# A change to a kernel

A Trainium2 kernel in Tile. Each change is traced through the code before it is run; then its result is given, and at the end why.

## The inputs

From the reference program:

~~~python
kernel_name = 'mk_decoder_preln_d2_seqx_r8_9a8519'
~~~

The reference program's inputs, by name, type and shape:

~~~text
x: float32 [16, 256, 128]
ctx_1024: float32 [16, 64, 128]
L0_attn_Wq: float32 [128, 1024]
L0_attn_Wk: float32 [128, 1024]
L0_attn_Wv: float32 [128, 1024]
L0_attn_Wo: float32 [1024, 128]
L0_attn_bo: float32 [128]
L0_xattn_W_lin: float32 [256, 128]
L0_xattn_b_lin: float32 [128]
L0_xattn_W_gate: float32 [256, 128]
L0_xattn_b_gate: float32 [128]
L0_ffn_ln_gamma: float32 [128]
L0_ffn_ln_beta: float32 [128]
L0_ffn_router_w: float32 [128, 8]
L0_ffn_gate_up_w: float32 [8, 128, 1024]
L0_ffn_down_w: float32 [8, 512, 128]
L0_ffn_shared_gate_up_w: float32 [128, 256]
L0_ffn_shared_down_w: float32 [128, 128]
L1_attn_qkv_w: float32 [384, 128]
L1_attn_qkv_b: float32 [384]
L1_attn_out_w: float32 [128, 128]
L1_attn_out_b: float32 [128]
L1_xattn_w_q: float32 [128, 128]
L1_xattn_w_kv: float32 [256, 128]
L1_xattn_w_out: float32 [128, 128]
L1_xattn_b_out: float32 [128]
L1_ffn_gate_w: float32 [128, 8]
L1_ffn_wg: float32 [8, 128, 64]
L1_ffn_wu: float32 [8, 128, 64]
L1_ffn_wd: float32 [8, 64, 128]
L1_ffn_sg: float32 [128, 128]
L1_ffn_su: float32 [128, 128]
L1_ffn_sd: float32 [128, 128]
~~~

## The kernel

This version passes the check below. Parts that the changes do not touch are left out, as marked.

~~~python
import math
from contextlib import ExitStack
import concourse.bass as bass
import concourse.tile as tile
from concourse import mybir
from concourse.masks import make_identity
from concourse._compat import with_exitstack
F32 = mybir.dt.float32
I32 = mybir.dt.int32
AF = mybir.ActivationFunctionType
ALU = mybir.AluOpType
AX = mybir.AxisListType
# ... lines 13 to 24 left out
EARLY_C = 6
EARLY = -(-(2 * CH * EARLY_C - E * (P - 1)) // P)
# ... lines 27 to 44 left out
def kernel_body(ctx: ExitStack, tc: tile.TileContext, a: dict, out: bass.AP):
# ... lines 46 to 163 left out
    slots = ctx.enter_context(tc.tile_pool(name="slots", bufs=1))
# ... lines 165 to 170 left out
    with ExitStack() as ph:
# ... lines 172 to 240 left out
        ps_m = ph.enter_context(tc.tile_pool(name="ps_m0", bufs=3, space=PSUM))
# ... lines 242 to 329 left out
        def scores(u):
# ... lines 331 to 333 left out
            heads = (2 * pair, 2 * pair + 1)
            for h in heads:
# ... lines 336 to 338 left out
            ):
                for h in heads:
# ... lines 341 to 346 left out
        def greatest(u, i):
            b, h = u[0], 2 * u[1] + i
            ps = ps_of.pop((b, h))
            pr = pr_of[b, h] = pp.tile([P, 3 * P], F32, tag="pr", name=f"p0_{b}_{h}")
            nm = nm_of[b, h] = small.tile([P, 2], F32, tag="nm0", name=f"nm0_{b}_{h}", bufs=8)
            for it, cols in PARTS:
                nc.vector.tensor_tensor_reduce(
                    out=pr[:, cols], in0=ps[:, cols],
                    in1=strip[:, h, P : 2 * P] if it == 0 else strip[:, h, :],
                    scale=1.0, scalar=3e38, op0=ALU.add, op1=ALU.min,
                    accum_out=nm[:, it : it + 1],
                )
        def exponentials(u, i):
            b, h = u[0], 2 * u[1] + i
            pr, nm = pr_of[b, h], nm_of.pop((b, h))
            sm = sm_of[b, h] = small.tile([P, 2], F32, tag="sm0", name=f"sm0_{b}_{h}", bufs=8)
            for it, cols in PARTS:
                nc.scalar.activation(
                    pr[:, cols], pr[:, cols], AF.Exp, bias=nm[:, it : it + 1], scale=-1.0,
                    accum_out=sm[:, it : it + 1],
                )
# ... lines 368 to 410 left out
        before = wpool.tile([P, P], F32, tag="before", name="before")
        first = wpool.tile([P, E], F32, tag="first", name="first")
        chosen = fp.tile([P, 2, NT, E], F32, tag="chosen", name="chosen")
        slot = fp.tile([P, 2, NT], F32, tag="slot", name="slot")
# ... lines 415 to 418 left out
        tiles = fp.tile([P, EARLY, E], F32, tag="tiles", name="tiles")
# ... lines 420 to 466 left out
        def front_pieces(c):
# ... lines 468 to 482 left out
            def mm_scores():
                ps = psum("ax", (P, N))
                for k, b in enumerate(seqs):
# ... lines 486 to 502 left out
            def mm_ctxw():
                ps = psum("cw", (P, 2, D))
                for k, b in enumerate(seqs):
# ... lines 506 to 579 left out
                nc.scalar.activation(g["xT"], g.pop("tp"), AF.Identity, bias=bet, scale=gam)
            def mm_logits():
                ps = psum("pl", (P, TPC, E))
                for t in range(TPC):
                    nc.tensor.matmul(
                        ps[:, t, :], g["xT"][:, t * P : (t + 1) * P], rw0, start=True, stop=True
                    )
            def p_logits():
                nc.vector.tensor_copy(held("lg", (P, TPC, E)), g.pop("pl"))
                ts = slice(t0, t0 + TPC)
                g["choice"] = choice(
                    g["lg"], TPC, f"f0_{c}", chosen[:, 0, ts, :], chosen[:, 1, ts, :],
                    g["xn2"][:, :, D + 1],
                )
            def p_first():
                next(g["choice"])
            def p_second():
                oh1, oh2, dm = next(g["choice"])
                nc.vector.tensor_copy(gap[:, t0 : t0 + TPC], dm)
                held("oh", (P, TPC, E))
                nc.vector.tensor_tensor(g["oh"], oh1, oh2, ALU.add)
                for t in range(TPC):
                    nc.vector.tensor_tensor(
                        seen[:, t0 + t + 1, :], seen[:, t0 + t, :], g["oh"][:, t, :], ALU.add
                    )
            def mm_pos():
                ps = psum("pos", (P, TPC, E))
                nc.tensor.matmul(ps, before, g["oh"], start=True, stop=False)
                nc.tensor.matmul(
                    ps, ones, seen[:, t0 : t0 + TPC, :], start=False, stop=True
                )
            def p_pos():
                ts = slice(t0, t0 + TPC)
                row = held("row", (P, TPC, E))
                nc.vector.tensor_tensor(
                    row, g.pop("pos"), first.unsqueeze(1).to_broadcast([P, TPC, E]), ALU.add
                )
                for k in range(2):
                    at = held("at", (P, TPC, E), 2)
                    nc.vector.tensor_tensor(at, chosen[:, k, ts, :], row, ALU.mult)
                    nc.vector.tensor_reduce(slot[:, k, ts], at, AX.X, ALU.add)
                nc.vector.tensor_copy(slot_in[:, :, ts], slot[:, :, ts])
            def p_put(t):
                for k in range(2):
                    put = nc.gpsimd.indirect_dma_start(
                        out=rows_in,
                        out_offset=bass.IndirectOffsetOnAxis(
                            slot_in[:, k, t0 + t : t0 + t + 1], 0
                        ),
                        in_=g["xn2"][:, t, :], in_offset=None,
                    )
                    for other in puts:
                        tc.declare_no_dep(
                            put.ins, other.ins, reason="slots of tokens are all different"
                        )
                    puts.append(put)
            def mm_sgate():
                nc.tensor.matmul(
                    psum("sg", (P, CH)), sgu0[:, 0:P], g["xT"], start=True, stop=True
                )
            def p_sgate():
                gs = held("gs", (P, CH))
                nc.vector.tensor_scalar(gs, g.pop("sg"), -10.0, 10.0, ALU.max, ALU.min)
                th = held("pre", (P, 2 * TPC, D)).rearrange("p t d -> p (t d)")[:, 0:CH]
                g["th"] = th
                nc.scalar.activation(th, gs, AF.Tanh, scale=0.5)
            def mm_sup():
                nc.tensor.matmul(
                    psum("su", (P, CH)), sgu0[:, P:], g["xT"], start=True, stop=True
                )
            def p_sup():
                gs = g["gs"]
                nc.vector.scalar_tensor_tensor(gs, g["th"], 1.0, gs, ALU.add, ALU.mult)
                nc.vector.tensor_tensor(gs, gs, g.pop("su"), ALU.mult)
            def mm_sdown():
                ps = psum("sy", (P, TPC, D))
                for t in range(TPC):
                    nc.tensor.matmul(
                        ps[:, t, :], g["gs"][:, t * P : (t + 1) * P], sdn0,
                        start=True, stop=True,
# ... lines 660 to 669 stand in the diff
                (mm_ctxw, lambda: (p_ctxw(), p_square())),
                (None, p_norm),
                (None, p_exp),
                (mm_sums, p_sums),
                (mm_spread, p_spread),
                (mm_gate, p_gate),
                (None, p_mix1),
                (None, p_mix2),
                (None, p_mix3),
# ... lines 679 to 684 stand in the diff
                (None, p_first),
                (None, p_second),
                (mm_pos, p_pos),
            ]
            return [
                *first_part,
                (None, lambda: p_put(0)),
                (mm_sgate, lambda: (p_put(1), p_sgate())),
                (mm_sup, lambda: (p_put(2), p_sup())),
                (mm_sdown, lambda: (p_put(3), p_sdown())),
            ] if c < EARLY_C else [
                *first_part,
                (None, lambda: [p_put(t) for t in range(TPC)]),
                (mm_sgate, p_sgate),
                (mm_sup, p_sup),
                (mm_sdown, p_sdown),
            ]
        def new(what, shape):
            return fp.tile(list(shape), F32, tag=f"t_{what}", name=f"t_{what}")
        def mm_counts(tiles_seen):
            ps = tabled["ps"] = room["m"].tile(
                [P, E], F32, tag="m", name=f"counts_{tiles_seen}"
            )
            nc.tensor.matmul(ps, ones, seen[:, tiles_seen, :], start=True, stop=True)
        def tiles_of(what, less):
            cnt = new("cnt", (P, E))
            nc.vector.tensor_scalar(cnt, tabled.pop("ps"), -float(less), None, ALU.add)
            big = new("big", (P, E, T // P))
            nc.vector.tensor_tensor(
                big, cnt.unsqueeze(2).to_broadcast([P, E, T // P]), full, ALU.is_gt
            )
            num = tabled[what] = new(what, (P, E))
            nc.vector.tensor_reduce(num, big, AX.X, ALU.add)
        def starts_of(what, num):
            sq = new("sq", (P, E, E))
            nc.vector.tensor_tensor(
                sq, num.unsqueeze(1).to_broadcast([P, E, E]), lower, ALU.mult
            )
            start = tabled[what] = new(what, (P, E))
            nc.vector.tensor_reduce(start, sq, AX.X, ALU.add)
        def entries(tab, n, start, done):
            at = slice(0, EARLY) if done is None else slice(EARLY, NTILE)
            d = new("d", (1, E))
            if done is None:
                nc.vector.tensor_scalar(d, start[0:1, :], -float(P), None, ALU.mult)
            else:
                nc.vector.tensor_tensor(d, done[0:1, :], start[0:1, :], ALU.subtract)
                nc.vector.tensor_scalar(d, d, float(P), None, ALU.mult)
            dd = new("dd", (1, E))
            nc.vector.tensor_copy(dd[:, 0:1], d[:, 0:1])
            nc.vector.tensor_tensor(dd[:, 1:E], d[:, 1:E], d[:, 0 : E - 1], ALU.subtract)
            ge = new("ge", (P, EARLY, E))[:, 0:n, :]
            nc.vector.tensor_tensor(
                ge, tiles[:, 0:n, :], start.unsqueeze(1).to_broadcast([P, n, E]), ALU.is_ge
            )
            ex = new("ex", (P, EARLY))[:, 0:n]
            nc.vector.tensor_reduce(ex, ge, AX.X, ALU.add)
            nc.vector.tensor_scalar(etab[:, at], ex, -1.0, float(E + 1), ALU.mult, ALU.add)
            yield
            nc.vector.tensor_scalar(ex, ex, -1.0, None, ALU.add)
            ge, ex = ge[0:1], ex[0:1]
            nc.vector.tensor_tensor(
                ge, ge, dd.unsqueeze(1).to_broadcast([1, n, E]), ALU.mult
            )
            row = new("row", (1, EARLY))[:, 0:n]
            nc.vector.tensor_reduce(row, ge, AX.X, ALU.add)
            nc.vector.scalar_tensor_tensor(
                row, tiles[0:1, 0:n, 0], float(P), row, ALU.mult, ALU.add
            )
            nc.vector.scalar_tensor_tensor(row, ex, float(T), row, ALU.mult, ALU.add)
            nc.vector.tensor_copy(tab[:, 0, 0:n], ex)
            yield row
        def early_pieces():
            def table():
                tiles_of("num_a", P - 1)
                starts_of("start_a", tabled["num_a"])
            def table2():
                start = tabled["start_a"]
                row = list(entries(tab_a, EARLY, start, None))[-1]
                nc.vector.tensor_copy(tab_a[:, 1, :], row)
                done = tabled["done"] = new("done", (P, E))
                nc.vector.tensor_scalar(done, start, -1.0, float(EARLY), ALU.mult, ALU.add)
                nc.vector.tensor_scalar(done, done, 0.0, None, ALU.max)
                nc.vector.tensor_tensor(done, done, tabled["num_a"], ALU.min)
            return [(lambda: mm_counts(EARLY_C * TPC), table), (None, table2)]
        def late_pieces():
            def table():
                tiles_of("num_b", 0)
                left = new("left", (P, E))
                nc.vector.tensor_tensor(left, tabled["num_b"], tabled["done"], ALU.subtract)
                starts_of("start_b", left)
                tabled["left"] = left
            def table2():
                tabled["rows"] = entries(tab_b, LATE, tabled["start_b"], tabled["done"])
                next(tabled["rows"])
            def table3():
                row = next(tabled["rows"])
                total = new("total2", (1, 1))
                nc.vector.tensor_reduce(total, tabled["left"][0:1, :], AX.X, ALU.add)
                live = new("live", (1, LATE))
                nc.vector.tensor_scalar(live, tiles[0:1, 0:LATE, 0], total, None, ALU.is_lt)
                nc.vector.tensor_tensor(row, row, spare, ALU.subtract)
                nc.vector.tensor_tensor(row, row, live, ALU.mult)
                nc.vector.tensor_tensor(tab_b[:, 1, :], row, spare, ALU.add)
            return [(lambda: mm_counts(NT), table), (None, table2), (None, table3)]
        def both():
            e2 = new("e2", (P, NT))
            shares(gap, weight[:, 1, :], weight[:, 0, :], e2)
        ordered = {
            mybir.EngineType.PE, mybir.EngineType.DVE, mybir.EngineType.Activation
        }
        with tc.manual_schedule(engines=ordered):
            for t0 in (0, 2):
                stats(0, t0)
            normed(0, nc.vector)
            bias_strips()
            biased(0)
            turn(0)
            turned(0)
            for g in range(2):
                for which in range(2):
                    qk_mm(g, which)
                    qk_out(g, which)
            front_constants()
            units = [(b, p) for b in range(B) for p in range(NPAIR)]
            side = {}
            def plan(first, pieces):
                for k, piece in enumerate(pieces):
                    side.setdefault(first + k, []).append(piece)
            plan(17, [(lambda h=h: ctx_turn(h), lambda h=h: ctx_turned(h)) for h in range(2)])
            for c in range(NCHUNK):
# ... lines 816 to 822 stand in the diff
            for j in range(steps // 2):
                b, p = divmod(2 * j, NPAIR)
                def at(lag):
                    k = 2 * (j - lag)
                    return units[k : k + 2] if 0 <= k < len(units) else []
                heads = [(u, k) for u in at(0) for k in range(2)]
                before_them = [(u, k) for u in at(1) for k in range(2)]
                pieces = []
                if 2 * j + 4 < len(units):
                    for which in range(2):
                        key = (j + 2, which)
                        pieces.append(
                            (lambda key=key: qk_mm(*key), None, lambda key=key: qk_out(*key))
                        )
                if b < B and p in (2, 6):
                    for jt in range(2):
                        key = (b, p // 4, jt)
                        pieces.append(
                            (lambda key=key: v_mm(*key), lambda key=key: v_out(*key), None)
                        )
                if p == 4 and 1 <= b <= B:
                    pieces.append((lambda: y_mm(b - 1), lambda: y_out(b - 1), None))
                if p == 6 and b % 2 == 0 and b // 2 + 1 < NCHUNK:
                    c = b // 2 + 1
                    pieces.append((lambda: turn(c), None, lambda: turned(c)))
                more = [side.get(i, []) for i in (2 * j, 2 * j + 1)]
                def run(k, part):
                    for piece in more[k]:
                        if piece[part]:
                            piece[part]()
                for u in at(0):
                    scores(u)
                for mm, _, _ in pieces[0:2]:
                    mm()
                run(0, 0)
                for mm, _, _ in pieces[2:]:
                    mm()
                for u in at(2):
# ... lines 861 to 875 stand in the diff
                        out_v()
                for u in at(2)[0:1]:
                    values_out(u[0], u[1] // 2)
                for u, k in before_them:
                    flip(u, k)
                run(1, 0)
                for u, k in before_them:
                    flipped(u, k)
                if b % 2 == 0 and b // 2 + 1 < NCHUNK:
                    c = b // 2 + 1
                    if p in (0, 2):
                        stats(c, p)
                    elif p == 4:
                        normed(c)
                    else:
                        biased(c)
                run(1, 1)
    pending = []
    def later(pool, shape, src, tag):
        t = pool.tile(list(shape), F32, tag=tag, name=tag)
        pending.append((t, src))
        return t
    lpool = ctx.enter_context(tc.tile_pool(name="w_late", bufs=1))
    DH1 = D // H
    wq_u = lpool.tile([P, D], F32, tag="wq_u", name="wq_u")
    wk_u = lpool.tile([P, D], F32, tag="wk_u", name="wk_u")
    for dst, src in ((wk_u, "L1_xattn_wk"), (wq_u, "L1_xattn_wq")):
        for g in range(4):
            pending.append((
                dst[:, g * 32 : (g + 1) * 32].rearrange("p (r d) -> p r d", r=4),
                a[src][:, g, :].rearrange("p (r k) -> p r k", r=4)[:, :, 0:DH1],
            ))
    wvx = later(lpool, [P, D], a["L1_xattn_wv"], "wvx")
    wox = later(lpool, [P, D], a["L1_xattn_wo"], "wox")
    boxb = later(lpool, [P, D], row_of(a["L1_xattn_b_out"]), "boxb")
    I1 = 64
    rw1 = later(lpool, [P, E], a["L1_ffn_gate_w"], "rw1")
    wg1 = later(lpool, [P, E, I1], a["L1_ffn_wg"].rearrange("e h i -> h e i"), "wg1")
    wu1 = later(lpool, [P, E, I1], a["L1_ffn_wu"].rearrange("e h i -> h e i"), "wu1")
    wd1 = later(
        lpool, [P, E // 2, D],
        a["L1_ffn_wd"].rearrange("e i h -> (e i) h").rearrange("(c p) h -> p c h", p=P),
        "wd1",
    )
    sg1 = later(lpool, [P, P], a["L1_ffn_sg"], "sg1")
    su1 = later(lpool, [P, P], a["L1_ffn_su"], "su1")
    sd1 = later(lpool, [P, D], a["L1_ffn_sd"], "sd1")
    kT = lpool.tile([P, B * S], F32, tag="kT", name="kTx")
    vbd = lpool.tile([P, B, H // 2, 32], F32, tag="vbd", name="vbd")
    nc.gpsimd.memset(vbd, 0.0)
    hmask = lpool.tile([P, H], F32, tag="hmask", name="hmask")
    nc.gpsimd.memset(hmask, 1.0)
    nc.gpsimd.affine_select(
        hmask, hmask, [[-DH1, H]], ALU.is_ge, 0.0, base=0, channel_multiplier=1
    )
    nc.gpsimd.affine_select(
        hmask, hmask, [[DH1, H]], ALU.is_ge, 0.0, base=DH1 - 1, channel_multiplier=-1
    )
    rmask = lpool.tile([P, 4], F32, tag="rmask", name="rmask")
    def late_constants(psum_pool, ptag):
        nc.vector.tensor_reduce(
            rmask, hmask.rearrange("p (g r) -> p r g", g=4), AX.X, ALU.max
        )
        ps = psum_pool.tile([P, D], F32, tag=ptag, name="pmean")
        nc.tensor.matmul(ps, ones, wq_u, start=True, stop=True)
        nc.vector.scalar_tensor_tensor(wq_u, ps, -1.0 / D, wq_u, ALU.mult, ALU.add)
        for half in range(2):
            cols = slice(half * 512, (half + 1) * 512)
            ps = psum_pool.tile([P, 512], F32, tag=ptag, name=f"pkx_{half}")
            nc.tensor.matmul(ps, wk_u, ctxT[:, cols], start=True, stop=True)
            nc.scalar.copy(kT[:, cols], ps)
        yield
        for b4 in range(0, B, 4):
            ps = psum_pool.tile([P, 4, 4, 2, 2, DH1], F32, tag=ptag, name=f"pvx_{b4}")
            for k in range(4):
                b = b4 + k
                for u in range(2):
                    nc.tensor.matmul(
                        ps[u * S : (u + 1) * S, k].rearrange("p g m u d -> p (g m u d)"),
                        ctxT[:, b * S : (b + 1) * S], wvx, start=True, stop=True,
                    )
            vb = vbd[:, b4 : b4 + 4, :, :].rearrange("p b (g m) c -> p b g m c", m=2)
            for u in range(2):
                for m in range(2):
# ... lines 960 to 992 left out
    with ExitStack() as ph:
# ... lines 994 to 1029 left out
            at = wk3.tile([P, 1], F32, tag="at", name=f"at_{i}")
# ... lines 1031 to 1084 left out
        plan(steps + EARLY + 4, [(None, piece) for piece in strip_pieces()])
        plan(steps + NTILE, [(None, both)])
# ... lines 1087 to 1142 left out
    with ExitStack() as ph:
# ... lines 1144 to 1150 left out
        xnT, qk, oa, on, lnv = {}, {}, {}, {}, {}
# ... lines 1152 to 1234 left out
                on[b] = qkvp.tile([P, 2, H, DH1], F32, tag="on", name=f"on1_{b}")
# ... lines 1236 to 1243 left out
            ps = m_of["on", b] = ps_m.tile([P, 2, P], F32, tag="m", name=f"onT1_{b}")
# ... lines 1245 to 1272 left out
        def greatest(u, i):
            b, h = u[0], heads_of(u[1])[i][0]
            ps = ps_of.pop((b, h))
            pr = pr_of[b, h] = pp.tile([P, 2, N], F32, tag="pr", name=f"p1_{b}_{h}")
            nm = nm_of[b, h] = small.tile([P, 2], F32, tag="nm1", name=f"nm1_{b}_{h}", bufs=8)
            for it in range(2):
                nc.vector.tensor_tensor_reduce(
                    out=pr[:, it, :], in0=ps[:, it, :],
                    in1=strip1[:, h, (1 - it) * P : (1 - it) * P + N],
                    scale=1.0, scalar=3e38, op0=ALU.add, op1=ALU.min,
                    accum_out=nm[:, it : it + 1],
                )
        def exponentials(u, i):
            b, h = u[0], heads_of(u[1])[i][0]
            pr, nm = pr_of[b, h], nm_of.pop((b, h))
            for it in range(2):
                nc.scalar.activation(
                    pr[:, it, :], pr[:, it, :], AF.Exp, bias=nm[:, it : it + 1], scale=-1.0
                )
# ... lines 1292 to 1324 left out
        with tc.manual_schedule(engines=ordered):
# ... lines 1326 to 1357 left out
            for i in range(n + 6):
# ... lines 1359 to 1362 left out
                pieces = []
                todo = [(nxt, p % 2, p // 2 * 2)]
                if b == 0:
                    todo = [(nxt, which, p * 2 - 4) for which in range(2)] if p > 1 else []
                    if p == 1:
                        pieces.append((lambda: turn(1), None, lambda: turned(1)))
                for key in todo if nxt < B else []:
                    out = lambda key=key: qk_out(*key)
                    pieces.append(
                        (lambda key=key: qk_mm(*key), *((None, out) if key[1] == 0 else (out, None)))
                    )
                if p == 2 and last >= 0:
                    pieces.append((lambda: norm_mm(last, 0), lambda: norm_out(last, 0), None))
                    pieces.append((lambda: norm_mm(last, 1), lambda: norm_out(last, 1), None))
                if p == 3 and b + 2 < B:
                    pieces.append((lambda: turn(b + 2), None, lambda: turned(b + 2)))
                if p == 3 and last >= 0:
                    pieces.append((lambda: on_mm(last), None, lambda: on_out(last)))
                if p == 3 and nxt < B:
                    pieces.append((lambda: v_mm(nxt), lambda: v_out(nxt), None))
                if p == 0 and last >= 1:
                    pieces.append((lambda: y_mm(last - 1), lambda: y_out(last - 1), None))
                def piece(k, part):
                    for done in pieces[k::3]:
# ... lines 1387 to 1391 left out
                parts = {
# ... lines 1393 to 1396 left out
                    "dG": lambda k: lagged(0, greatest, k),
# ... lines 1398 to 1400 left out
                    "aE": lambda k: lagged(0, exponentials, k),
# ... lines 1402 to 1408 left out
    with ExitStack() as ph:
# ... lines 1410 to 1420 left out
        held = {}
# ... lines 1422 to 1481 left out
        def greatest(u):
            nm = held["nm", u] = small.tile([P, 4, 4], F32, tag="nmx", name=f"nmx_{u}")
            nc.vector.tensor_reduce(nm, sx[:, :, u % 2, :, :], AX.X, ALU.max, negate=True)
# ... lines 1485 to 1678 left out
        for i in range(TPC):
            for key, what in (
                ("S", scores), ("G", greatest), ("B", below), ("E", exponential), ("R", sums),
# ... lines 1682 to 1699 left out
        PLAN = (
# ... lines 1701 to 1709 left out
        plan = [part.split(":") for part in PLAN.split()]
        with tc.manual_schedule(engines=ordered | {mybir.EngineType.Pool}):
            first = min(int(lag) for _, lag in plan)
            last = max(int(lag) for _, lag in plan)
            for c0 in range(first, NCHUNK + last):
                for part, lag in plan:
# ... lines 1716 to 1764 left out
~~~

## The check

Each version is built for the chip and then run in the instruction-level simulator with its race detector on. The run must end, and the outputs must be finite and agree with the reference within bounds. A version can fail by a data race, a semaphore race, a deadlock, NaN or inf, wrong values, a read of memory that it has not written, or a refusal by the build. The simulator fills memory that was never written with NaN and refuses most reads of bytes that still belong to an earlier tile. Tile gives a tile its slot at its first write; tiles of one tag take their slots in the order in which the code first writes them, while other ready work may be reordered; a deadlock over slots is found when the kernel is built.

## Change 1, to the kernel above

~~~diff
--- before.py
+++ after.py
@@ -660,10 +660,12 @@
                     )
             def p_sdown():
                 nc.vector.tensor_tensor(x[c], x[c], g.pop("sy"), ALU.add)
+            wait = [], [(None, lambda: None)]
             first_part = [
                 (None, lambda: stats(c, 0, "x0")),
                 (None, lambda: stats(c, 2, "x0")),
                 (None, lambda: root(c, "x0")),
+                *wait[c <= EARLY_C],
                 (None, p_centred),
                 (mm_turn, p_turned),
                 (mm_scores, p_leaky),
@@ -679,6 +681,7 @@
                 (None, lambda: stats(c, 0, "f0")),
                 (None, lambda: stats(c, 2, "f0")),
                 (None, p_root2),
+                *wait[c < EARLY_C - 1],
                 (None, p_centred2),
                 (mm_turn2, p_turned2),
                 (mm_logits, p_logits),
@@ -816,7 +819,7 @@
                 first_step = 16 * c + 22
                 plan(first_step, front_pieces(c))
                 if c == EARLY_C - 1:
-                    plan(first_step + 24, early_pieces())
+                    plan(first_step + 25, early_pieces())
                 if c == NCHUNK - 1:
                     plan(first_step + 25, late_pieces())
             steps = 8 * (B - 1) + 14
@@ -861,15 +864,13 @@
                     values(u)
                 for u, k in before_them:
                     scaled(u, k)
-                for u, k in heads:
-                    greatest(u, k)
                 outs = [out for _, _, out in pieces if out]
-                for n, (u, k) in enumerate(heads):
-                    exponentials(u, k)
-                    if n % 2 == 0 and outs:
+                for n in range(4):
+                    if heads:
+                        greatest(*heads[n])
+                        exponentials(*heads[n])
+                    if n < 3 and outs:
                         outs.pop(0)()
-                for out in outs:
-                    out()
                 run(0, 1)
                 for _, out_v, _ in pieces:
                     if out_v:
~~~

### Trace

**Step 1. The diff, hunk by hunk.**
- Hunk 1: `wait = [], [(None, lambda: None)]`, plus `*wait[c <= EARLY_C]` after `root`. One empty step for c = 0..6; later pieces of those chunks move by 1.
- Hunk 2: `*wait[c < EARLY_C - 1]` after `p_root2`. A second empty step for c = 0..4; pieces from `p_centred2` move by 2 in all.
- Hunk 3: `early_pieces()` moves from `first_step + 24` to `+ 25`. Touches the "m" tag, `seen`, `tab_a`, `etab`.
- Hunk 4: `greatest` and `exponentials` alternate per head; `outs` are popped after heads 0, 1 and 2. Touches tags "pr", "nm0", "sm0", and the order of `qk_out` and `turned` on the ordered queues.

**Step 2. Are the new Python forms sound?** `wait` is a tuple of two lists and a bool indexes it. `run` does `if piece[part]: piece[part]()`, so part 0 is skipped and part 1 calls a function that emits nothing. The last empty step is chunk 6's, at 118 + 3 = 121. With B = 16 (`kT` holds B*S = 1024 columns and S = 64 from the two halves of P), steps = 8*15 + 14 = 134, so every empty step runs under the printed `run`.

**Step 3. Steps by number.** Old offsets: stats 0 and 1, root 2, centred 3, turn 4, scores 5, ctxw 6, norm 7, exp 8, sums 9, spread 10, gate 11, mix 12 to 14, f0 stats 15 and 16, root2 17, centred2 18, turn2 19, logits 20, first 21, second 22, pos 23, put 24, sgate 25, sup 26, sdown 27. New length is 30 pieces for c = 0..4, 29 for c = 5 and 6, 28 for c = 7. Chunks start 16 apart, so at most two overlap: 30 is below 32.

**Step 4. Does the early table still see all its counts?** `mm_counts(EARLY_C * TPC)` reads `seen[:, 24, :]`, written by chunk 5's `p_second`. That chunk starts at 102 and has one empty step, so `p_second` is at 102 + 23 = 125, `mm_pos` at 126, `mm_counts` at 127, `table2` at 128. The matmul is emitted two steps after the writer, as before. Both table steps precede 134. Chunk 5's puts now fall at 127 to 130 and its `p_sdown` at 130, also inside the phase.

**Step 5. The late table.** Chunk 6's `p_second` moves to 118 + 23 = 141. Chunk 7 starts at 134 without empty steps; its `p_second` stays at 156 and `late_pieces` at 159. `seen` for chunk 7 builds on chunk 6's last slice: 141 precedes 156. Had chunk 7 moved, 159 would still be later, but it did not.

**Step 6. Which orders between neighbouring chunks flip?** For c ≤ 4 a tail piece t is at t + 2 and the next chunk's head piece h ≥ 3 at h + 17. Within one step chunk c's piece comes first, since `plan` appended it first. Tail leads when t ≤ h + 15; formerly when t ≤ h + 16. Only pairs with t = h + 16 flip: turn2/centred, logits/turn, first/scores, second/ctxw, pos/norm, put/exp, sgate/sums, sup/spread, sdown/gate.

The tag "pre" is rewritten by `p_sgate` for `th` and read by `p_sup`. New: sgate 27, sup 28, next mix1 29. A head use of "pre" from the mix onward still follows `p_sup`; a use at gate, step 28, also follows it because chunk c goes first. The other writers of "pre" are in omitted lines.

**Step 7. Root results overlapping.** Old: root2 at 17, centred2 at 18 ahead of the next chunk's root at 18. New for c ≤ 4: root2(c) and root(c+1) both at 18, centred2 and centred at 20. Would two live results need one slot? If both used one tag with one buffer, the second root would wait on a reader of the first; were that reader behind a reader of the second in an ordered queue, the build would find a deadlock. The calls pass `"x0"` and `"f0"` as separate keys, and the f0 and x0 statistics already overlapped in the old version (f0 at 15 to 17, x0 from 16). The allocation of the result is omitted, so this is a residual risk, not a finding.

**Step 8. PSUM slots, three of tag "m" in the pool shown.** For c ≤ 4, two side matmuls in one step are now turn2/turn (21), logits/scores (22), sgate/spread (27), sup/gate (28). Formerly logits/turn (20), sgate/sums, sup/spread and sdown/gate coincided too.

Worst iteration: offset 28, p = 34 mod 8 = 2, with two qk tiles, two side tiles, two v tiles, supposing all use "m". Side tile 2 needs qk 0 freed, v 0 needs qk 1, v 1 needs side 1. The readers are emitted as `outs`, then `run(0, 1)`, then `out_v`, so each freed tile is an earlier one. `qk_out` sits behind `greatest`, whose `scores` are emitted before all of these matmuls. No cycle appears. Old offset 20 had the same p = 2 pattern.

Chunks 6 and 7 also meet two at a time in the second phase (turn2 and turn at 20); the old version already paired pieces there, though that pool is omitted.

**Step 9. Are all `outs` drained?** Third parts come from at most two qk pieces and one `turned` at p = 6; v and y carry None. Three pops at n = 0, 1, 2 cover three. With 128 units, `at(0)` gives two units or none, so `heads` has four entries or none and `heads[n]` is in range. For 2j ≥ 128 no qk is planned and `if heads` guards the calls.

**Step 10. Alternating heads.** `greatest(u, k)` writes all of `pr` and `nm` for its head before `exponentials(u, k)` reads them. "pr", "nm0" and "sm0" are first written in the same order within each tag. Tile supplies the semaphores between DVE and ACT. Could an earlier `qk_out` hold up a later `greatest` it depends on? `qk_out` reads a PSUM tile filled by matmuls emitted earlier, and all four `scores` were emitted before those; `greatest` 1 to 3 read other tiles. The loop closes without a back edge. PSUM reads by the engines are of separate tiles, and two live tiles never share a bank.

**Step 11. Longer lives.** `xn2` lives from 20 to 29 and is next made at 36. `x[c]` is last updated at 16c + 51 instead of 49; a ring of four would already have been late for the stats at 16c + 48, and a ring of five is needed at 64. Neither boundary is crossed.

**Step 12. Weighing.** No certain fault was found. The riskiest new access is the next chunk's root result written while root2's still waits for `p_centred2`; the separate keys `root(c, "x0")` and "f0" argue for distinct tiles, but the allocation is not printed. If it fails, a slot deadlock at build is the likeliest form. The forecast is a pass.

Verdict before the run: it passes the check (chance of passing: 79 in 100).

### Result

The version passed the check. It also gave the right result on a Trainium2 chip.

## Why change 1 passed

A near version deadlocked:

~~~text
DeadlockException: Deadlock detected!
Tile pv0_6_0_0_3480 (needed by I-3481, InstMatmult from kernel.py::309) is waiting for a slot of tag 'm' of pool 'ps_m0' (bufs=3); all of that tag's slots are held by pre0_1_3470, pre1_1_3471, su_0_3468.
If the tiles on a line above must be live at the same time, raise bufs= for their tag or give some of them another tag.
  line 1763, in kernel: with tile.TileContext(nc) as tc:
~~~

From that version to this one:

~~~diff
--- before.py
+++ after.py
@@ -682,5 +682,5 @@
                 (None, lambda: stats(c, 2, "f0")),
                 (None, p_root2),
-                *wait[c < EARLY_C],
+                *wait[c < EARLY_C - 1],
                 (None, p_centred2),
                 (mm_turn2, p_turned2),
@@ -820,5 +820,5 @@
                 plan(first_step, front_pieces(c))
                 if c == EARLY_C - 1:
-                    plan(first_step + 26, early_pieces())
+                    plan(first_step + 25, early_pieces())
                 if c == NCHUNK - 1:
                     plan(first_step + 25, late_pieces())
@@ -872,9 +872,8 @@
                     if n < 3 and outs:
                         outs.pop(0)()
-                    if n == 1:
-                        for _, out_v, _ in pieces:
-                            if out_v:
-                                out_v()
                 run(0, 1)
+                for _, out_v, _ in pieces:
+                    if out_v:
+                        out_v()
                 for u in at(2)[0:1]:
                     values_out(u[0], u[1] // 2)
~~~

The tightest place is an iteration at `p == 2` where a chunk's `mm_sup` meets the next chunk's `mm_gate`. The new empty steps put them together, for chunks 0 and 1 at step 50; before, `sdown` met `gate`, on an odd step.

PE order is qk tiles, `run(0, 0)`, then `pieces[2:]`, which hold `v_mm`. The message shows `su_0` (3468), `pre0_1` (3470) and `pre1_1` (3471) filling all three 'm' slots when `pv0_6_0_0` (3480) asks. The two `pre` tiles are likely chunk 1's gate, since they are numbered after `su_0`; `mm_gate` is not printed. So `pv0_6_0_0` needs a side reader, emitted in `run(0, 1)`.

Here `run(0, 1)` precedes the `out_v()` loop, so the side readers are issued first and free slots. The near version called `out_v()` at `n == 1`. A `v_out` there waits for a matmul that has no slot, and holds its queue ahead of the readers that would free one: a cycle, which the build reports.

The deciding rule comes from the code and the message: on engines in `manual_schedule`, the reader that frees a slot must not stand behind a reader of the tile waiting for it.

The trace in hindsight. The forecast was right. Step 8 decided it: it took offset 28 and named the closing order, `outs`, then `run(0, 1)`, then `out_v`.

Step 8 is false in its counts. "two side tiles" should be three: `su_0`, `pre0_1`, `pre1_1`. "Side tile 2 needs qk 0 freed, v 0 needs qk 1, v 1 needs side 1": with three side tiles the second needs qk 0, the third qk 1, and v 0 needs `su_0`. Its "p = 34 mod 8" is sound: 22 mod 8 is 6, and 6 + 28 = 34.

Step 6's list of flipped pairs is too short. It leaves out the pairs with h below 3 (second f0 stats/first x0 stats, root2/second x0 stats, centred2/root), and chunk 6 against chunk 7, where pairs with t = h + 16 flip as well. The pass shows that none of these did harm.

Steps 7 and 8 rested on left-out lines: the root allocation and which pieces use "m". The pass settles step 7's doubt about a slot deadlock at build.

To carry over. When pieces sharing a PSUM tag are shifted into one step, or their readers are reordered under a manual schedule, count every tile each piece takes and check that the reader freeing a slot is issued before any reader of the tile waiting for it.
